# A change to a kernel

A Trainium2 kernel in raw Bass. Each change is traced through the code before it is run; then its result is given, and at the end why.

## The inputs

The reference program's inputs, by name, type and shape:

~~~text
dense_ctx: float32 [2048, 16]
ids: int32 [2048, 40]
tbl_0: float32 [125000, 64]
tbl_1: float32 [1000, 64]
tbl_2: float32 [12500, 64]
tbl_3: float32 [1000, 64]
tbl_4: float32 [125000, 64]
tbl_5: float32 [1250, 64]
tbl_6: float32 [125000, 64]
tbl_7: float32 [1250, 64]
tbl_8: float32 [1000, 64]
tbl_9: float32 [1000, 64]
tbl_10: float32 [1000, 64]
tbl_11: float32 [1000, 64]
tbl_12: float32 [1000, 64]
tbl_13: float32 [1000, 64]
tbl_14: float32 [1000, 64]
tbl_15: float32 [1250, 64]
tbl_16: float32 [1250, 64]
tbl_17: float32 [12500, 64]
tbl_18: float32 [1000, 64]
tbl_19: float32 [1000, 64]
tbl_20: float32 [1250, 64]
tbl_21: float32 [1000, 64]
tbl_22: float32 [1000, 64]
tbl_23: float32 [1250, 64]
tbl_24: float32 [12500, 64]
tbl_25: float32 [12500, 64]
tbl_26: float32 [12500, 64]
tbl_27: float32 [1250, 64]
tbl_28: float32 [1000, 64]
tbl_29: float32 [1000, 64]
tbl_30: float32 [12500, 64]
tbl_31: float32 [1250, 64]
tbl_32: float32 [12500, 64]
tbl_33: float32 [1250, 64]
tbl_34: float32 [1250, 64]
tbl_35: float32 [1250, 64]
tbl_36: float32 [1250, 64]
tbl_37: float32 [1250, 64]
tbl_38: float32 [1250, 64]
tbl_39: float32 [1250, 64]
W_top1: float32 [796, 512]
b_top1: float32 [512]
W_top2: float32 [512, 256]
b_top2: float32 [256]
W_top3: float32 [256, 1]
L0_rec_W: float32 [780, 64, 64]
~~~

## The kernel

This version passes the check below. Lines that stand in the diff are not repeated here, as marked.

~~~python
import concourse.bass as bass
from concourse import mybir
from contextlib import ExitStack
BATCH, FIELDS, DIM = 2048, 40, 64
PAIRS = FIELDS * (FIELDS - 1) // 2
DENSE, H1, H2 = 16, 512, 256
VOCAB = [125000, 1000, 12500, 1000, 125000, 1250, 125000, 1250, 1000, 1000, 1000, 1000, 1000, 1000, 1000,
         1250, 1250, 12500, 1000, 1000, 1250, 1000, 1000, 1250, 12500, 12500, 12500, 1250, 1000, 1000,
         12500, 1250, 12500, 1250, 1250, 1250, 1250, 1250, 1250, 1250]
P = 128
CB = 512
# ... lines 12 to 86 stand in the diff
    with ctx:
        def sb(name, shape, dt=f32):
# ... lines 89 to 105 stand in the diff
        b1s = sb("b1s", [P, M1])
        b2s = sb("b2s", [P, M2])
        ident = sb("ident", [P, P])
        band = sb("band", [P, 62])
        u = ctx.enter_context(nc.psum_tensor("u", [P, UBUF, 2, CB], f32))
        zacc = ctx.enter_context(nc.psum_tensor("zacc", [P, CB], f32))
        tacc = ctx.enter_context(nc.psum_tensor("tacc", [P, CB], f32))
# ... lines 113 to 125 stand in the diff
        sums_done = sem("sums_done")
        z_copied = sem("z_copied")
        top_ready = sem("top_ready")
# ... lines 129 to 161 stand in the diff
            pool.wait_ge(ident_made, 1)
            pool.affine_select(out=ident[:, :], in_=ident[:, :], compare_op=ALU.not_equal, fill=1.0, base=0,
                               pattern=[[-1, P]], channel_multiplier=1).then_inc(ident_made, 1)
            pool.wait_ge(index_loaded, 16)
            def gather_chunk(c):
                if not (isinstance(c, int) and c == 0):
                    for i in range(GRING):
                        pool.wait_ge(rows_gathered[i], c * (T // GRING * 2 * SUB * 16))
                pool.tensor_copy(index_now[:, :], index[:, bass.ds(c * SUB * FIELDS, SUB * FIELDS)]
# ... lines 171 to 182 stand in the diff
                            col = s * FIELDS + f
                            pool.indirect_dma_start(
                                out=gathered[:, t % GRING, s, e * DIM:(e + 1) * DIM], out_offset=None,
                                in_=tables[f],
                                in_offset=bass.IndirectOffsetOnAxis(
                                    ap=index_now[:, col:col + 1].bitcast(u32), axis=0),
                            ).then_inc(rows_gathered[t % GRING], 16)
# ... lines 190 to 218 stand in the diff
                    act.wait_ge(top_ready, (c - 1) * TOP_GROUPS + M1)
                rows = DENSE_ROW if g == ZG - 1 else P
                nc.scalar.activation(z[0:rows, g, :], zacc[0:rows, :], ACT.Copy).then_inc(z_copied, 1)
                if g == 0:
                    act.dma_start(z[DENSE_ROW:LASTK, ZG - 1, :],
                                  dense[:, bass.ds(c * CB, CB)]).then_inc(dense_loaded, 16)
            def copy_top(c, item):
                layer, m, _, _ = item
                done = {1: 0, 2: M1, 3: M1 + M2}[layer] + m
                act.wait_ge(top_ready, c * TOP_GROUPS + done + 1)
                if layer == 1:
                    ins = nc.scalar.activation(h1[:, m, :], tacc[:, :], ACT.Relu, bias=b1s[:, m:m + 1])
# ... lines 231 to 260 stand in the diff
                    copy_top(CHUNKS - 1, item)
        @block.vector
        def _(dve):
            dve.memset(band[:, :], 0.0).then_inc(band_made, 1)
# ... lines 265 to 289 stand in the diff
            def transpose_step(c, ahead, i, b):
                for h in (0, 1):
                    t = 2 * i + h
                    turns = (c + ahead) * (T // GRING) + t // GRING + 1
                    pe.wait_ge(rows_gathered[t % GRING], turns * (2 * SUB * 16))
                    for s in range(SUB):
# ... lines 296 to 344 stand in the diff
                    rows = LASTK if q == ZG - 1 else P
                    last = nc.tensor.matmul(tacc[:, :], w1s[0:rows, q, m * P:(m + 1) * P], z[0:rows, q, :],
                                            start=(q == 0), stop=end)
                elif layer == 2:
                    last = nc.tensor.matmul(tacc[:, :], w2s[:, q, m * P:(m + 1) * P], h1[:, q, :],
                                            start=(q == 0), stop=end)
                else:
                    last = nc.tensor.matmul(tacc[0:1, :], w3s[:, q:q + 1], h2[:, q, :], start=(q == 0), stop=end)
                if end:
# ... lines 354 to 396 stand in the diff
    from concourse.bass_utils import run_bass_kernel_spmd
    nc = bacc.Bacc("TRN2", target_bir_lowering=False, num_devices=1)
    arrays = {}
    def given(name, a):
        a = np.ascontiguousarray(a)
        arrays[name] = a
        return nc.dram_tensor(name, a.shape, mybir.dt.from_np(a.dtype), kind="ExternalInput").ap()
    ids = np.asarray(inputs["ids"])
# ... lines 405 to 433 stand in the diff
~~~

## The check

Each version is built for the chip and then run in the instruction-level simulator with its race detector on. The run must end, and the outputs must be finite and agree with the reference within bounds. A version can fail by a data race, a semaphore race, a deadlock, NaN or inf, wrong values, a read of memory that it has not written, or a refusal by the build. The simulator fills memory that was never written with NaN and refuses most reads of bytes that still belong to an earlier tile. The race detector takes semaphore waits and drains, with what follows from them, as order. Queue order serves between TensorE's matmuls and transposes, except in the row-tile case below; on another engine it does not order a compute instruction's write after an earlier compute instruction's read, whatever the distance. It also counts as data races, when nothing orders them, two engines on one PSUM bank and 32-partition quadrant, reads included; two matmuls from different row tiles of one tiling mode into one bank and quadrant; and two Pool instructions in which different Q7 cores both read or both write the same 16 partitions, the cores being counted from each operand's start partition. A wait on an engine's compute instruction covers its earlier compute instructions. Most reads of SBUF or PSUM bytes last written under another tensor's name are refused, padding included.

## Change 1, to the kernel above

~~~diff
--- before.py
+++ after.py
@@ -12,75 +12,115 @@
 CHUNKS = BATCH // CB
 SUB = CB // P
 T = FIELDS // 2
-def step_list():
-    out = []
-    for k in range(T):
-        if k % 2:
-            out.append(("half", k - 1, None))
-        out += [("full", k, t) for t in range(k + 1, T)]
-    return out
-STEPS = step_list()
-N = len(STEPS)
-LAST_OF_K = {k: max(n for n, s in enumerate(STEPS)
-                    if (s[0] == "full" and s[1] == k) or (s[0] == "half" and s[1] + 1 == k)) for k in range(T)}
-FIRST_OF_K = {k: (min(n for n, s in enumerate(STEPS) if (s[0] == "full" and s[1] == k) or
-                      (s[0] == "half" and s[1] + 1 == k))) for k in range(T)}
+def step_list(blocks):
+    steps, visits = [], []
+    for lo, hi in blocks:
+        for k in range(hi):
+            first = len(steps)
+            if k % 2 and k > lo:
+                steps.append((len(visits), k - 1, None))
+                visits[-1][2] = first
+            steps += [(len(visits), k, t) for t in range(max(lo, k + 1), hi)]
+            visits.append([k, first, len(steps) - 1])
+    return steps, visits
+N = T * T // 2
 ZSTEPS = 32
 ZG = -(-N // ZSTEPS)
 DENSE_ROW = 96
 LASTK = DENSE_ROW + DENSE
+WS = 5
+WSLOTS = N // WS
+WRING = 4
+RAWRING = 2
+WCOLS = 2 * P
+XRING = 4
+GRING = 4
+PRING = 4
+UBUF = 3
+TSTEPS = T // 2
+LAG = 2
+M1, M2 = H1 // P, H2 // P
+TOP_GROUPS = M1 + M2 + 1
+TOP_AT = 2
+BATCHES = N // 2
 def z_place(n, h):
     g = n // ZSTEPS
     s = 2 * (n - g * ZSTEPS) + h
     ways = 3 if g == ZG - 1 else 4
     return g, s % ways, s // ways
-def z_rows():
-    def pair(i, j):
-        return i * FIELDS - i * (i + 1) // 2 + (j - i - 1)
-    out = []
-    for n, (kind, k, t) in enumerate(STEPS):
-        for h in (0, 1):
-            g, c, q = z_place(n, h)
-            row = g * P + 32 * c + 2 * q
-            if kind == "full":
-                out += [(row + e, pair(2 * k + h, 2 * t + e)) for e in (0, 1)]
-            else:
-                out.append((row + 1, pair(2 * (k + h), 2 * (k + h) + 1)))
-    return out
-WS = 10
-WSLOTS = N // WS
-WRING = 4
-XRING = 4
-GRING = 4
-PRING = 4
-UBUF = 3
-TSTEPS = T // 2
-TAT = [12 + 19 * i for i in range(TSTEPS)]
-LAG = 2
-M1, M2 = H1 // P, H2 // P
-TOP_AT = 2
-BATCHES = N // 2
-def top_items():
-    return ([(1, m, q, q == ZG - 1) for m in range(M1) for q in range(ZG)] +
-            [(2, m, q, q == M1 - 1) for m in range(M2) for q in range(M1)] +
-            [(3, 0, q, q == M2 - 1) for q in range(M2)])
-TOPS = top_items()
-TOP_GROUPS = M1 + M2 + 1
-def chunk_order(top, prefetch):
-    out = []
-    tops = list(TOPS) if top else []
-    for n in range(N):
-        if n >= TOP_AT and tops:
-            out.append(("top", tops.pop(0)))
-        out.append(("pairs", n))
-        if prefetch and n in TAT:
-            out.append(("transpose", TAT.index(n)))
-        if n % 2 and n >= LAG + 1:
-            out.append(("sum", (n - 1 - LAG) // 2))
-    out += [("sum", j) for j in range((N - LAG) // 2, BATCHES)]
-    return out
-def pair_tower(nc, ids, tables, w_pairs, dense, w1, b1, w2, b2, w3, y):
-    f32, i32, u32 = mybir.dt.float32, mybir.dt.int32, mybir.dt.uint32
+def pair(i, j):
+    return i * FIELDS - i * (i + 1) // 2 + (j - i - 1)
+TOPS = ([(1, m, q, q == ZG - 1) for m in range(M1) for q in range(ZG)] +
+        [(2, m, q, q == M1 - 1) for m in range(M2) for q in range(M1)] +
+        [(3, 0, q, q == M2 - 1) for q in range(M2)])
+class Plan:
+    def __init__(self, first, prefetch):
+        self.first = first
+        self.steps, self.visits = step_list([(0, 4), (4, 8), (8, 12), (12, T)] if first else [(0, T)])
+        assert len(self.steps) == N and len(self.visits) % XRING == 0
+        where = {s[1:]: n for n, s in enumerate(step_list([(0, T)])[0])}
+        self.image = [where[s[1:]] for s in self.steps]
+        out = []
+        tops = [] if first else list(TOPS)
+        own = 0
+        staged = 0 if first else 2
+        split = 0
+        later = []
+        ahead = [84 + 12 * i if first else 12 + 19 * i for i in range(TSTEPS)]
+        def need(t):
+            nonlocal own
+            while first and own <= t // 2:
+                out.append(("transpose", 0, own))
+                own += 1
+        for n, (v, k, t) in enumerate(self.steps):
+            need(k + 1 if t is None else t)
+            while later and later[0][0] <= n:
+                out.append(later.pop(0)[1])
+            while staged < len(self.visits) and self.visits[max(staged - 2, 0)][1] <= n and (
+                    not first or self.visits[staged][0] // 2 < own):
+                out.append(("stage", 0, staged))
+                later.append((n if staged <= v + 1 else n + 2, ("spread", 0, staged)))
+                staged += 1
+            while later and later[0][0] <= n:
+                out.append(later.pop(0)[1])
+            while first and split < WSLOTS and (split - WRING + 1) * WS <= n:
+                out.append(("split", split))
+                split += 1
+            if n >= TOP_AT and tops:
+                out.append(("top", tops.pop(0)))
+            out.append(("pairs", n))
+            if prefetch and n in ahead:
+                out.append(("transpose", 1, ahead.index(n)))
+            if n % 2 and n >= LAG + 1:
+                out.append(("sum", (n - 1 - LAG) // 2))
+        assert staged == len(self.visits) and not later
+        out += [("sum", j) for j in range((N - LAG) // 2, BATCHES)]
+        if prefetch:
+            out += [("stage", 1, 0), ("stage", 1, 1), ("spread", 1, 0), ("spread", 1, 1)]
+        out.append(("last z",))
+        self.order = out
+        uses = [o for o in out if o[0] in ("pairs", "transpose")]
+        self.buffer = {o: i % UBUF for i, o in enumerate(uses)}
+        self.before = {o: uses[i - UBUF] if i >= UBUF else None for i, o in enumerate(uses)}
+    def z_rows(self):
+        out = []
+        for n, (_, k, t) in enumerate(self.steps):
+            for h in (0, 1):
+                g, c, q = z_place(n, h)
+                row = g * P + 32 * c + 2 * q
+                if t is None:
+                    out.append((row + 1, pair(2 * (k + h), 2 * (k + h) + 1)))
+                else:
+                    out += [(row + e, pair(2 * k + h, 2 * t + e)) for e in (0, 1)]
+        return out
+FIRST, MIDDLE, LAST = Plan(True, True), Plan(False, True), Plan(False, False)
+def visits_before(c):
+    if isinstance(c, int) and c == 0:
+        return 0
+    return len(FIRST.visits) + (c - 1) * T
+def pair_tower(nc, ids, tables, w_pairs, dense, w1_first, w1_rest, b1, w2, b2, w3, y):
+    f32, f32r = mybir.dt.float32, mybir.dt.float32r
+    i32, u32 = mybir.dt.int32, mybir.dt.uint32
     ALU = mybir.AluOpType
     ACT = mybir.ActivationFunctionType
     ctx = ExitStack()
@@ -89,17 +129,20 @@
             return ctx.enter_context(nc.sbuf_tensor(name, shape, dt))
         def sem(name):
             return ctx.enter_context(nc.semaphore(name))
+        w_split = nc.dram_tensor("w_split", (P, N * WCOLS), f32, kind="Internal").ap()
+        weights = sb("weights", [P, WRING, WS * WCOLS], f32r)
+        staged = sb("staged", [P, XRING, 2, 2, CB], f32r)
         index = sb("index", [P, CHUNKS * SUB * FIELDS], i32)
         index_now = sb("index_now", [P, SUB * FIELDS], i32)
         gathered = sb("gathered", [P, GRING, SUB, 2 * DIM])
         emb = sb("emb", [P, 2 * T, CB])
-        staged = sb("staged", [P, XRING, CB])
-        weights = sb("weights", [P, WRING, WS * P])
         prod = sb("prod", [P, PRING, 2, CB])
         z = sb("z", [P, ZG, CB])
-        h1 = sb("h1", [P, M1, CB])
-        h2 = sb("h2", [P, M2, CB])
-        ysb = sb("ysb", [1, BATCH])
+        hidden = sb("hidden", [P, (M1 + M2) * CB])
+        h1 = hidden[:, 0:M1 * CB].rearrange("p (m n) -> p m n", m=M1)
+        h2 = hidden[:, M1 * CB:(M1 + M2) * CB].rearrange("p (m n) -> p m n", m=M2)
+        raw = hidden[:, 0:RAWRING * WS * WCOLS].rearrange("p (r n) -> p r n", r=RAWRING)
+        ysb = sb("ysb", [1, CB])
         w1s = sb("w1s", [P, ZG, H1])
         w2s = sb("w2s", [P, M1, H2])
         w3s = sb("w3s", [P, M2])
@@ -113,13 +156,20 @@
         index_loaded = sem("index_loaded")
         index_copied = sem("index_copied")
         small_loaded = sem("small_loaded")
+        w1_loaded = sem("w1_loaded")
         dense_loaded = sem("dense_loaded")
         ident_made = sem("ident_made")
         band_made = sem("band_made")
+        raw_loaded = [sem(f"raw_loaded{i}") for i in range(RAWRING)]
+        high_ready = sem("high_ready")
+        split_ready = sem("split_ready")
+        w_stored = [sem(f"w_stored{i}") for i in range(WRING)]
         w_loaded = [sem(f"w_loaded{i}") for i in range(WRING)]
         rows_gathered = [sem(f"rows_gathered{i}") for i in range(GRING)]
         rows_transposed = sem("rows_transposed")
         emb_ready = sem("emb_ready")
+        x_high = sem("x_high")
+        x_low = sem("x_low")
         staged_ready = sem("staged_ready")
         u_ready = sem("u_ready")
         prod_ready = sem("prod_ready")
@@ -129,33 +179,53 @@
         top_copied = sem("top_copied")
         out_stored = sem("out_stored")
         block = ctx.enter_context(nc.Block())
-        def emb_base(c, chunks_ahead):
+        def emb_base(c, ahead):
             if isinstance(c, int):
-                return (c + chunks_ahead) % 2 * T
-            return (c - 1) * T if chunks_ahead else (2 - c) * T
-        def chunks(engine, body, prologue=None):
-            body(0, top=False, prefetch=True)
+                return (c + ahead) % 2 * T
+            return (c - 1) * T if ahead else (2 - c) * T
+        def alone(engine, c):
+            if not isinstance(c, int):
+                engine.nop(nofuse=True)
+        def chunks(engine, body):
+            body(0, FIRST)
             with engine.Fori(1, CHUNKS - 1) as c:
-                body(c, top=True, prefetch=True)
-            body(CHUNKS - 1, top=True, prefetch=False)
+                body(c, MIDDLE)
+            body(CHUNKS - 1, LAST)
         @block.sync
         def _(sp):
             sp.dma_start(index[:, :], ids[:, :]).then_inc(index_loaded, 16)
-            sp.dma_start(w1s[:, :, :], w1).then_inc(small_loaded, 16)
+            def load_raw(s):
+                if s >= RAWRING:
+                    sp.wait_ge(split_ready, s - RAWRING + 1)
+                for r in range(WS):
+                    at = FIRST.image[s * WS + r] * WCOLS
+                    for half in (0, 1):
+                        sp.dma_start(raw[half * DIM:(half + 1) * DIM, s % RAWRING, r * WCOLS:(r + 1) * WCOLS],
+                                     w_pairs[:, at:at + WCOLS]).then_inc(raw_loaded[s % RAWRING], 16)
+            for s in range(RAWRING):
+                load_raw(s)
             sp.dma_start(w2s[:, :, :], w2).then_inc(small_loaded, 16)
             sp.dma_start(w3s[:, :], w3).then_inc(small_loaded, 16)
             sp.dma_start(b1s[:, :], b1).then_inc(small_loaded, 16)
             sp.dma_start(b2s[:, :], b2).then_inc(small_loaded, 16)
-            def body(c, top, prefetch):
+            sp.dma_start(w1s[:, :, :], w1_first).then_inc(w1_loaded, 16)
+            for s in range(WSLOTS):
+                sp.wait_ge(split_ready, s + 1)
+                for r in range(WS):
+                    at = FIRST.image[s * WS + r] * WCOLS
+                    sp.dma_start(w_split[:, at:at + WCOLS], weights[:, s % WRING, r * WCOLS:(r + 1) * WCOLS].bitcast(f32)
+                                 ).then_inc(w_stored[s % WRING], 16)
+                if s + RAWRING < WSLOTS:
+                    load_raw(s + RAWRING)
+            for i in range(WRING):
+                sp.wait_ge(w_stored[i], WSLOTS // WRING * WS * 16)
+            def load(c):
                 for s in range(WSLOTS):
-                    if not (isinstance(c, int) and c * WSLOTS + s < WRING):
-                        sp.wait_ge(u_ready, c * N + (s - WRING + 1) * WS)
-                    sp.dma_start(weights[:, s % WRING, :],
-                                 w_pairs[:, s * WS * P:(s + 1) * WS * P]).then_inc(w_loaded[s % WRING], 16)
-            chunks(sp, body)
-            sp.wait_ge(top_copied, CHUNKS * TOP_GROUPS)
-            sp.dma_start(y, ysb[:, :]).then_inc(out_stored, 16)
-            sp.wait_ge(out_stored, 16)
+                    sp.wait_ge(u_ready, c * N + (s - WRING + 1) * WS)
+                    sp.dma_start(weights[:, s % WRING, :].bitcast(f32),
+                                 w_split[:, s * WS * WCOLS:(s + 1) * WS * WCOLS]).then_inc(w_loaded[s % WRING], 16)
+            with sp.Fori(1, CHUNKS) as c:
+                load(c)
         @block.gpsimd
         def _(pool):
             pool.memset(ident[:, :], 0.0).then_inc(ident_made, 1)
@@ -171,12 +241,9 @@
                                  ).then_inc(index_copied, 1)
                 pool.wait_ge(index_copied, c + 1)
                 for t in range(T):
-                    if isinstance(c, int) and c == 0:
-                        if t >= GRING:
-                            pool.wait_ge(rows_transposed, (t - GRING) // 2 + 1)
-                    else:
+                    if not (isinstance(c, int) and c == 0 and t < GRING):
                         pool.wait_ge(rows_transposed, c * TSTEPS + (t - GRING) // 2 + 1)
-                    pool.nop(nofuse=True)
+                    alone(pool, c)
                     for s in range(SUB):
                         for e in (0, 1):
                             f = 2 * t + e
@@ -190,29 +257,49 @@
             gather_chunk(0)
             with pool.Fori(1, CHUNKS) as c:
                 gather_chunk(c)
+        def slot_is_new(c, v):
+            return isinstance(c, int) and c == 0 and v < XRING
+        def staged_slot_free(engine, c, v, plan):
+            if v >= XRING:
+                engine.wait_ge(u_ready, c * N + plan.visits[v - XRING][2] + 1)
+            elif not slot_is_new(c, v):
+                engine.wait_ge(u_ready, (c - 1) * N + last_use(v) + 1)
+        def last_use(v):
+            return max(p.visits[len(p.visits) - XRING + v][2] for p in (FIRST, MIDDLE))
         @block.scalar
         def _(act):
-            act.wait_ge(small_loaded, 5 * 16)
-            def copy_emb(c, ahead, i):
+            def copy_emb(c, ahead, i, plan):
                 act.wait_ge(rows_transposed, (c + ahead) * TSTEPS + i + 1)
                 if not (isinstance(c, int) and c + ahead < 2):
                     act.wait_ge(prod_ready, (c + ahead - 1) * N)
-                act.nop(nofuse=True)
+                alone(act, c)
                 nc.scalar.activation(emb[:, bass.ds(emb_base(c, ahead) + 2 * i, 2), :],
-                                     u[:, t_buffer(ahead, i), :, :], ACT.Copy).then_inc(emb_ready, 1)
-            def t_buffer(ahead, i):
-                return PRE_U[i] if not ahead else BODY_U[("transpose", i)]
-            def stage(c, ahead, k):
+                                     u[:, plan.buffer["transpose", ahead, i], :, :], ACT.Copy).then_inc(emb_ready, 1)
+            def stage(c, ahead, v, plan):
+                k = MIDDLE.visits[v][0] if ahead else plan.visits[v][0]
                 act.wait_ge(emb_ready, (c + ahead) * TSTEPS + k // 2 + 1)
-                if k >= XRING:
-                    act.wait_ge(u_ready, (c + ahead) * N + LAST_OF_K[k - XRING + 1] + 1)
-                elif not (isinstance(c, int) and c + ahead == 0):
-                    before = T - XRING + k
-                    act.wait_ge(u_ready, (c + ahead - 1) * N + LAST_OF_K[min(before + 1, T - 1)] + 1)
-                act.nop(nofuse=True)
-                nc.scalar.activation(staged[:, k % XRING, :],
-                                     emb[:, bass.ds(emb_base(c, ahead) + k, 1), :].rearrange("p o n -> p (o n)"),
-                                     ACT.Copy).then_inc(staged_ready, 1)
+                staged_slot_free(act, c + ahead, v, plan)
+                alone(act, c)
+                for e in (0, 1):
+                    x = emb[e * DIM:(e + 1) * DIM, bass.ds(emb_base(c, ahead) + k, 1), :].rearrange("p o n -> p (o n)")
+                    for half in (0, 1):
+                        ins = nc.scalar.activation(staged[half * DIM:(half + 1) * DIM, v % XRING, e, 0, :], x,
+                                                   ACT.Copy)
+                ins.then_inc(x_high, 1)
+            def spread(c, ahead, v):
+                act.wait_ge(x_low, visits_before(c + ahead) + v + 1)
+                for e in (0, 1):
+                    low = staged[:, v % XRING, e, 1, :]
+                    ins = nc.scalar.activation(low[(1 - e) * DIM:(2 - e) * DIM, :],
+                                               low[e * DIM:(e + 1) * DIM, :].bitcast(f32), ACT.Copy)
+                ins.then_inc(staged_ready, 1)
+            def split_high(s):
+                act.wait_ge(raw_loaded[s % RAWRING], (s // RAWRING + 1) * 2 * WS * 16)
+                if s >= WRING:
+                    act.wait_ge(u_ready, (s - WRING + 1) * WS)
+                    act.wait_ge(w_stored[s % WRING], s // WRING * WS * 16)
+                nc.scalar.activation(weights[:, s % WRING, :], raw[:, s % RAWRING, :], ACT.Copy
+                                     ).then_inc(high_ready, 1)
             def copy_z(c, g):
                 act.wait_ge(sums_done, c * BATCHES + min((g + 1) * ZSTEPS // 2, BATCHES))
                 if g == 0 and not (isinstance(c, int) and c == 0):
@@ -231,30 +318,31 @@
                 elif layer == 2:
                     ins = nc.scalar.activation(h2[:, m, :], tacc[:, :], ACT.Relu, bias=b2s[:, m:m + 1])
                 else:
-                    act.nop(nofuse=True)
-                    ins = nc.scalar.activation(ysb[0:1, bass.ds(c * CB, CB)], tacc[0:1, :], ACT.Copy)
+                    ins = nc.scalar.activation(ysb[0:1, :], tacc[0:1, :], ACT.Copy)
                 ins.then_inc(top_copied, 1)
-            for i in range(TSTEPS):
-                copy_emb(0, 0, i)
-            stage(0, 0, 0)
-            stage(0, 0, 1)
-            def body(c, top, prefetch):
-                for kind, x in chunk_order(top, prefetch):
-                    if kind == "pairs":
-                        for k in range(2, T):
-                            if x == FIRST_OF_K[k - 1]:
-                                stage(c, 0, k)
-                    elif kind == "transpose":
-                        copy_emb(c, 1, x)
-                    elif kind == "sum":
-                        if (x + 1) * 2 % ZSTEPS == 0:
-                            copy_z(c, (x + 1) * 2 // ZSTEPS - 1)
-                    elif x[3]:
-                        copy_top(c - 1, x)
-                if prefetch:
-                    stage(c, 1, 0)
-                    stage(c, 1, 1)
-                copy_z(c, ZG - 1)
+                if layer == 3:
+                    act.wait_ge(top_copied, (c + 1) * TOP_GROUPS)
+                    act.dma_start(y[:, bass.ds(c * CB, CB)], ysb[0:1, :]).then_inc(out_stored, 16)
+                    act.wait_ge(out_stored, (c + 1) * 16)
+            def body(c, plan):
+                for o in plan.order:
+                    if o[0] == "transpose":
+                        copy_emb(c, o[1], o[2], plan)
+                    elif o[0] == "stage":
+                        stage(c, o[1], o[2], plan)
+                    elif o[0] == "spread":
+                        spread(c, o[1], o[2])
+                    elif o[0] == "split":
+                        split_high(o[1])
+                    elif o[0] == "sum" and (o[1] + 1) * 2 % ZSTEPS == 0:
+                        copy_z(c, (o[1] + 1) * 2 // ZSTEPS - 1)
+                    elif o[0] == "last z":
+                        copy_z(c, ZG - 1)
+                    elif o[0] == "top" and o[1][3]:
+                        copy_top(c - 1, o[1])
+                        if o[1][0] == 1 and o[1][1] == M1 - 1 and plan is MIDDLE:
+                            act.dma_start(w1s[:, :, :], w1_rest).then_inc(w1_loaded, 16)
+            act.wait_ge(small_loaded, 4 * 16)
             chunks(act, body)
             for item in TOPS:
                 if item[3]:
@@ -265,25 +353,45 @@
             dve.wait_ge(band_made, 1)
             dve.memset(band[0:DIM, 30:31], 1.0).then_inc(band_made, 1)
             dve.memset(band[DIM:P, 31:32], 1.0).then_inc(band_made, 1)
-            def body(c, top, prefetch):
-                for n, (kind, k, t) in enumerate(STEPS):
-                    if n == 0:
-                        dve.wait_ge(emb_ready, (c + 1) * TSTEPS)
-                    dve.wait_ge(u_ready, c * N + n + 1)
-                    if not (isinstance(c, int) and c * N + n < PRING):
-                        dve.wait_ge(sums_done, c * BATCHES + (n - PRING) // 2 + 1)
-                    if not isinstance(c, int):
-                        dve.nop(nofuse=True)
-                    b = BODY_U[("pairs", n)]
-                    e0 = emb_base(c, 0)
-                    if kind == "full":
-                        x_t = emb[:, bass.ds(e0 + t, 1), :].broadcast_to([P, 2, CB])
-                        nc.vector.tensor_tensor(prod[:, n % PRING, :, :], u[:, b, :, :], x_t,
-                                                ALU.mult).then_inc(prod_ready, 1)
-                    else:
-                        nc.vector.tensor_tensor(prod[DIM:P, n % PRING, :, :], u[DIM:P, b, :, :],
-                                                emb[DIM:P, bass.ds(e0 + k, 2), :],
-                                                ALU.mult).then_inc(prod_ready, 1)
+            def low_parts(c, ahead, v, plan):
+                k = MIDDLE.visits[v][0] if ahead else plan.visits[v][0]
+                dve.wait_ge(x_high, visits_before(c + ahead) + v + 1)
+                alone(dve, c)
+                for e in (0, 1):
+                    own = slice(e * DIM, (e + 1) * DIM)
+                    x = emb[own, bass.ds(emb_base(c, ahead) + k, 1), :].rearrange("p o n -> p (o n)")
+                    ins = nc.vector.tensor_tensor(staged[own, v % XRING, e, 1, :], x,
+                                                  staged[own, v % XRING, e, 0, :].bitcast(f32), ALU.subtract)
+                ins.then_inc(x_low, 1)
+            def split_low(s):
+                dve.wait_ge(high_ready, s + 1)
+                w = weights[DIM:P, s % WRING, :]
+                nc.vector.tensor_tensor(w, raw[DIM:P, s % RAWRING, :], w.bitcast(f32), ALU.subtract
+                                        ).then_inc(split_ready, 1)
+            def multiply(c, n, plan):
+                _, k, t = plan.steps[n]
+                if plan is FIRST:
+                    dve.wait_ge(emb_ready, (k + 1 if t is None else t) // 2 + 1)
+                elif n == 0:
+                    dve.wait_ge(emb_ready, (c + 1) * TSTEPS)
+                dve.wait_ge(u_ready, c * N + n + 1)
+                if not (isinstance(c, int) and c * N + n < PRING):
+                    dve.wait_ge(sums_done, c * BATCHES + (n - PRING) // 2 + 1)
+                alone(dve, c)
+                if t is None:
+                    x = emb[:, bass.ds(emb_base(c, 0) + k, 2), :]
+                else:
+                    x = emb[:, bass.ds(emb_base(c, 0) + t, 1), :].broadcast_to([P, 2, CB])
+                nc.vector.tensor_tensor(prod[:, n % PRING, :, :], u[:, plan.buffer["pairs", n], :, :], x,
+                                        ALU.mult).then_inc(prod_ready, 1)
+            def body(c, plan):
+                for o in plan.order:
+                    if o[0] == "stage":
+                        low_parts(c, o[1], o[2], plan)
+                    elif o[0] == "split":
+                        split_low(o[1])
+                    elif o[0] == "pairs":
+                        multiply(c, o[1], plan)
             chunks(dve, body)
         @block.tensor
         def _(pe):
@@ -296,49 +404,46 @@
                         last = nc.tensor.transpose(u[:, b, h, s * P:(s + 1) * P],
                                                    gathered[:, t % GRING, s, :], ident[:, :])
                 last.then_inc(rows_transposed, 1)
-            def pair_step(c, n, b):
-                kind, k, t = STEPS[n]
+            def pair_step(c, n, plan):
+                v, k, t = plan.steps[n]
+                s = n // WS
                 if n % WS == 0:
-                    s = n // WS
-                    pe.wait_ge(w_loaded[s % WRING], (c * (WSLOTS // WRING) + s // WRING + 1) * 16)
-                w0 = n % WS * P
-                w = weights[:, n // WS % WRING, w0:w0 + P]
-                if n == FIRST_OF_K[k + (kind == "half")] or n == 0:
-                    pe.wait_ge(staged_ready, c * T + k + (kind == "half") + 1)
-                if kind == "half":
-                    pe.nop(nofuse=True)
+                    if plan is FIRST:
+                        pe.wait_ge(split_ready, s + 1)
+                    else:
+                        pe.wait_ge(w_loaded[s % WRING], ((c - 1) * (WSLOTS // WRING) + s // WRING + 1) * 16)
+                if n == plan.visits[v][1] or n == 0:
+                    pe.wait_ge(staged_ready, visits_before(c) + v + 1)
                 for h in (0, 1):
-                    if kind == "full":
-                        last = nc.tensor.matmul(u[:, b, h, :], w[h * DIM:(h + 1) * DIM, :],
-                                                staged[h * DIM:(h + 1) * DIM, k % XRING, :], start=True, stop=True)
-                    else:
-                        last = nc.tensor.matmul(u[DIM:P, b, h, :], w[0:DIM, h * DIM:(h + 1) * DIM],
-                                                staged[0:DIM, (k + h) % XRING, :], start=True, stop=True)
+                    w0 = (n % WS * 2 + h) * P
+                    w = weights[:, s % WRING, w0:w0 + P]
+                    x = staged[:, (v if t is not None else v - 1 + h) % XRING, h if t is not None else 0, :, :]
+                    for part in (0, 1):
+                        last = nc.tensor.matmul(u[:, plan.buffer["pairs", n], h, :], w, x[:, part, :],
+                                                start=(part == 0), stop=(part == 1))
                 last.then_inc(u_ready, 1)
             def sum_step(c, j):
                 pe.wait_ge(prod_ready, c * N + 2 * j + 2)
                 if j % (ZSTEPS // 2) == 0 and not (isinstance(c, int) and c == 0 and j == 0):
                     pe.wait_ge(z_copied, c * ZG + j // (ZSTEPS // 2))
-                if STEPS[2 * j][0] == "half":
-                    pe.nop(nofuse=True)
                 for n in (2 * j, 2 * j + 1):
                     for h in (0, 1):
                         g, cg, q = z_place(n, h)
-                        lo = 0 if STEPS[n][0] == "full" else DIM
-                        ends = [s for s in range(2 * g * ZSTEPS, min(2 * (g + 1) * ZSTEPS, 2 * N))
-                                if z_place(s // 2, s % 2)[1] == cg]
-                        last = nc.tensor.matmul(zacc[32 * cg:32 * cg + 32, :], band[lo:P, 30 - 2 * q:62 - 2 * q],
-                                                prod[lo:P, n % PRING, h, :], start=(q == 0),
-                                                stop=(2 * n + h == ends[-1]))
+                        end = not any(z_place(s // 2, s % 2)[:2] == (g, cg) for s in range(2 * n + h + 1, 2 * N))
+                        last = nc.tensor.matmul(zacc[32 * cg:32 * cg + 32, :], band[:, 30 - 2 * q:62 - 2 * q],
+                                                prod[:, n % PRING, h, :], start=(q == 0), stop=end)
                 last.then_inc(sums_done, 1)
             def top_step(c, item):
                 layer, m, q, end = item
                 if q == 0:
                     group = {1: 0, 2: M1, 3: M1 + M2}[layer] + m
                     if not (isinstance(c, int) and c == 0 and group == 0):
-                        pe.wait_ge(top_copied, c * TOP_GROUPS + group)
+                        if isinstance(c, int) or group:
+                            pe.wait_ge(top_copied, c * TOP_GROUPS + group)
                 if layer == 1 and m == 0:
                     pe.wait_ge(z_copied, c * ZG + q + 1)
+                    if q == 0:
+                        pe.wait_ge(w1_loaded, (min(c, 2) + 1) * 16 if isinstance(c, int) else (c + 1) * 16)
                     if q == ZG - 1:
                         pe.wait_ge(dense_loaded, (c + 1) * 16)
                 if layer == 1:
@@ -354,43 +459,31 @@
                     last.then_inc(top_ready, 1)
             pe.wait_ge(ident_made, 2)
             pe.wait_ge(band_made, 3)
-            pe.wait_ge(small_loaded, 5 * 16)
-            for i in range(TSTEPS):
-                if i >= UBUF:
-                    pe.wait_ge(emb_ready, i - UBUF + 1)
-                transpose_step(0, 0, i, PRE_U[i])
-            def body(c, top, prefetch):
-                order = chunk_order(top, prefetch)
-                uses = [o for o in order if o[0] in ("pairs", "transpose")]
-                for o in order:
-                    if o in uses:
-                        at = uses.index(o)
-                        if at == 0:
+            pe.wait_ge(small_loaded, 4 * 16)
+            def body(c, plan):
+                begun = False
+                for o in plan.order:
+                    if o[0] in ("pairs", "transpose"):
+                        if not begun and plan is not FIRST:
                             pe.wait_ge(emb_ready, (c + 1) * TSTEPS)
-                            if not (isinstance(c, int) and c == 0):
-                                pe.wait_ge(prod_ready, c * N)
-                        before = [p for p in uses[:at] if BODY_U[p] == BODY_U[o]]
-                        if before:
-                            kind, x = before[-1]
-                            if kind == "pairs":
-                                pe.wait_ge(prod_ready, c * N + x + 1)
+                            pe.wait_ge(prod_ready, c * N)
+                        begun = True
+                        if plan.before[o]:
+                            if plan.before[o][0] == "pairs":
+                                pe.wait_ge(prod_ready, c * N + plan.before[o][1] + 1)
                             else:
-                                pe.wait_ge(emb_ready, (c + 1) * TSTEPS + x + 1)
+                                pe.wait_ge(emb_ready, (c + plan.before[o][1]) * TSTEPS + plan.before[o][2] + 1)
                     if o[0] == "pairs":
-                        pair_step(c, o[1], BODY_U[o])
+                        pair_step(c, o[1], plan)
                     elif o[0] == "transpose":
-                        transpose_step(c, 1, o[1], BODY_U[o])
+                        transpose_step(c, o[1], o[2], plan.buffer[o])
                     elif o[0] == "sum":
                         sum_step(c, o[1])
-                    else:
+                    elif o[0] == "top":
                         top_step(c - 1, o[1])
             chunks(pe, body)
             for item in TOPS:
                 top_step(CHUNKS - 1, item)
-def _uses(prefetch):
-    return [o for o in chunk_order(False, prefetch) if o[0] in ("pairs", "transpose")]
-BODY_U = {o: i % UBUF for i, o in enumerate(_uses(True))}
-PRE_U = [i % UBUF for i in range(TSTEPS)]
 def kernel(**inputs):
     import numpy as np
     import concourse.bacc as bacc
@@ -405,29 +498,29 @@
     ids = given("ids", ids.reshape(CHUNKS * SUB, P, FIELDS).transpose(1, 0, 2).reshape(P, -1))
     tables = [given(f"tbl_{f}", np.asarray(inputs[f"tbl_{f}"])) for f in range(FIELDS)]
     w = np.asarray(inputs["L0_rec_W"])
-    def pair(i, j):
-        return i * FIELDS - i * (i + 1) // 2 + (j - i - 1)
-    w_pairs = np.zeros((P, N, P), w.dtype)
-    for n, (kind, k, t) in enumerate(STEPS):
+    w_pairs = np.zeros((DIM, N, 2, P), w.dtype)
+    for n, (_, k, t) in enumerate(MIDDLE.steps):
         for h in (0, 1):
-            if kind == "full":
+            if t is None:
+                w_pairs[:, n, h, DIM:] = w[pair(2 * (k + h), 2 * (k + h) + 1)]
+            else:
                 for e in (0, 1):
-                    w_pairs[h * DIM:(h + 1) * DIM, n, e * DIM:(e + 1) * DIM] = w[pair(2 * k + h, 2 * t + e)]
-            else:
-                w_pairs[0:DIM, n, h * DIM:(h + 1) * DIM] = w[pair(2 * (k + h), 2 * (k + h) + 1)]
-    w_pairs = given("w_pairs", w_pairs.reshape(P, N * P))
+                    w_pairs[:, n, h, e * DIM:(e + 1) * DIM] = w[pair(2 * k + h, 2 * t + e)]
+    w_pairs = given("w_pairs", w_pairs.reshape(DIM, N * WCOLS))
     top1 = np.asarray(inputs["W_top1"])
-    w1 = np.zeros((ZG * P, H1), top1.dtype)
-    for row, p in z_rows():
-        w1[row] = top1[p]
-    w1[(ZG - 1) * P + DENSE_ROW:(ZG - 1) * P + LASTK] = top1[PAIRS:]
-    w1 = given("w_top1", w1.reshape(ZG, P, H1).transpose(1, 0, 2))
+    w1 = []
+    for name, plan in (("w_top1_first", FIRST), ("w_top1_rest", MIDDLE)):
+        rows = np.zeros((ZG * P, H1), top1.dtype)
+        for row, p in plan.z_rows():
+            rows[row] = top1[p]
+        rows[(ZG - 1) * P + DENSE_ROW:(ZG - 1) * P + LASTK] = top1[PAIRS:]
+        w1.append(given(name, rows.reshape(ZG, P, H1).transpose(1, 0, 2)))
     w2 = given("w_top2", np.asarray(inputs["W_top2"]).reshape(M1, P, H2).transpose(1, 0, 2))
     w3 = given("w_top3", np.asarray(inputs["W_top3"]).reshape(M2, P).T)
     b1 = given("b_top1", np.asarray(inputs["b_top1"]).reshape(M1, P).T)
     b2 = given("b_top2", np.asarray(inputs["b_top2"]).reshape(M2, P).T)
     dense = given("dense", np.asarray(inputs["dense_ctx"]).T)
     y = nc.dram_tensor("y", (BATCH, 1), mybir.dt.float32, kind="ExternalOutput").ap()
-    pair_tower(nc, ids, tables, w_pairs, dense, w1, b1, w2, b2, w3, y.rearrange("b o -> o b"))
+    pair_tower(nc, ids, tables, w_pairs, dense, w1[0], w1[1], b1, w2, b2, w3, y.rearrange("b o -> o b"))
     r = run_bass_kernel_spmd(nc, [arrays], core_ids=[0])
     return r.results[0]["y"]
~~~

### Trace

1. Hunks in order.
 - Constants: `Plan` replaces the step list. FIRST has four blocks, MIDDLE and LAST have one. `WS` becomes 5.
 - Tensors: `w_split` in DRAM; f32r `weights` and `staged`; `hidden`, which holds h1, h2 and raw; a smaller `ysb`.
 - Semaphores: w1_loaded, raw_loaded, high_ready, split_ready, w_stored, x_high, x_low.
 - SP: loads raw weights, stores the split image, then reloads it per chunk.
 - Pool: simplified ring wait.
 - Act: stage, spread, split_high, y stores, w1 reload.
 - DVE: low_parts, split_low, full-width multiply.
 - PE: two K=128 matmuls per half, a new wait for w1, changed waits for tacc and the u buffers.
 - Host: new weight layouts.

2. Does SBUF fit? Bytes per partition:
 - weights 20480, staged 32768, index 2560, index_now 640, gathered 8192, emb 81920, prod 16384
 - z 14336, hidden 12288, ysb 2048, w1s 14336, w2s 4096, small tables 32, ident 512, band 248

 The sum is 210840. The Trainium skill's SBUF page gives about 208 KiB usable, so about 2,000 bytes remain. PSUM is 6 banks for u plus two, which is 8. raw needs 2*1280 = 2560 columns of hidden's 3072.

3. Are the steps counted correctly? Block sizes are 8, 24, 40 and 128, sum 200 = N. Visits are 4+8+12+20 = 44, and 44 % 4 = 0. `visits[-1][2] = first` extends the even visit to the half step that reads slot v-1. Visit 0 has steps 0..2 and its last use becomes 3. The last visit of each block holds only its half step, so none is empty.

4. Can a staged slot be overwritten early, or can staging deadlock?
 - Visit 4 is emitted at n=6 (`visits[2][1]`) and waits u_ready >= 3+1. That is an earlier step.
 - Its spread falls due at n=8, which is its first use, and `later` is popped before ("pairs", 8).
 - In general visit v-4's last use is at most visit v-3's first step, which precedes the emission point.
 - MIDDLE stages visit 2 at n=0 and waits (c-1)*200+last_use(2)+1 = c*200. This is met by the previous body.
 - Across chunks `visits_before` gives 0, 44, 64, 84, all multiples of 4, so slots continue.

5. Is staged fully written and ordered? Act writes high parts into both halves for e=0,1, then x_high. DVE waits x_high and writes low into its own half. Act waits x_low, copies low to the other half, then staged_ready. PE waits visits_before(c)+v+1 at the visit's first step. Inputs of the subtract start on the same partition. A later stage write follows PE's u_ready, which follows the spread and so DVE's reads.

6. The weight split.
 - Slot 0: Act waits raw_loaded[0] >= 160, ten DMAs of 16, and increments high_ready. DVE waits for it and rewrites partitions 64:128 as raw minus high, then split_ready.
 - Slot 4, at n=5: Act waits u_ready >= 5 and w_stored[0] >= 80. These cover PE's reads and the five stores; the stores follow split_ready.
 - Slot 39: raw_loaded[1] >= 20*160 = 3200.
 - `load_raw(s + RAWRING)` waits split_ready >= s+1, after both raw readers.
 - Each semaphore's next round is issued only after its former full count was observed, so no mixed count can satisfy a wait.

7. Does the reload race? SP first waits 800 on each w_stored, so the DRAM image has landed. At c=1, s=0 it waits u_ready >= 185, and slot 0's last steps are 180..184. PE waits ((1-1)*10+0+1)*16 = 16. The image index maps FIRST's order to MIDDLE's, as does the host's w_pairs.

8. Does h1 overwrite raw while it is read? h1's first write waits top_ready, after PE consumed every split slot of chunk 0; split_ready covers DVE and, through high_ready, Act. Both are views of one tensor name, `hidden`.

9. emb. Own transposes need `t // 2`; by n=79 own is 10, and prefetch begins at 84, so emb_ready counts 1..10 and then 11..20. At chunk 2, half 0 is rewritten after prod_ready >= 200. DVE's low_parts precede that on DVE, and Act's stage reads precede those through x_high. FIRST's multiply waits for the exact t; `need` has already forced its transpose.

10. u and tacc.
 - u: each use waits for the use three back. In MIDDLE and LAST the first use waits prod_ready c*200 and emb_ready (c+1)*10, which covers former tenants.
 - tacc: with loop c the group 0 wait is dropped. At loop c=2 is Act's layer 3 copy finished? The 38 top items run at n=2..39. emb_ready 30 comes from an Act copy at n=183 of the former body, later on Act, and PE waits on it before pairs 0. Closed. LAST waits 14.

11. w1. SP posts 16, and the loop's Act loads make 32 and 48. The waits are 16, 32, then 48 for chunks 2 and 3. Each reload follows top_ready of layer 1's last group, so PE has stopped reading.

12. Do engines wait on later entries of the plan? DVE step 6 needs sum 1, emitted at n=5. PE sum 16 needs z_copied 1; Act's copy_z(0) sits at sum 15. Tail stages wait for finished pairs, and z group 6 follows sum 99. No cycle appears. Pool at c=1, t=0 waits rows_transposed >= 9, which frees slots 0 and 1.

13. Values. K=128 yields (Whi+Wlo)(xhi+xlo). Half steps have zero columns 0:64, so the added u rows are zero, multiply finite emb, and meet zero w1 rows. FIRST has its own w1. ysb is stored and out_stored awaited before reuse.

14. Operand legality. Both matmul operands are f32r; Act and DVE write f32r. The reload is a DMA through `.bitcast(f32)` on HWDGE, so no cast is asked, which the skill's DMA page would restrict to GpSimd. Whether the builder insists that a compute instruction round f32r data is not stated by the Trainium skill; the bytes were rounded before storage.

15. No ordering or value fault was found. The riskiest access is the DMA reload of f32r weights: `sp.wait_ge(w_stored[i], ...)` and the u_ready wait close its order, and the builder's view of it, together with the narrow SBUF margin, is the residual doubt. The forecast is a pass, with a build refusal as the chief alternative.

Verdict before the run: it passes the check (chance of passing: 73 in 100).

### Result

The version passed the check.

## Why change 1 passed

A near version deadlocked:

~~~text
DeadlockException: Deadlock detected!
simulate(): machine quiescent with 43 timeline(s) still parked — deadlock:
  core 0 I-1215: parked on SemWait { wait: SyncWait { sync_type: semaphore, id: 123, ant_name: Some("rows_transposed"), wait_mode: sem_ge_imm, wait_value: Some(5), wait_reg: None }, receive_overhead_ns: 8 }
  core 0 I-181: parked on SemWait { wait: SyncWait { sync_type: semaphore, id: 110, ant_name: Some("split_ready"), wait_mode: sem_ge_imm, wait_value: Some(7), wait_reg: None }, receive_overhead_ns: 0 }
[cut]
~~~

From that version to this one:

~~~diff
--- before.py
+++ after.py
@@ -67,4 +67,5 @@
         split = 0
         later = []
+        ahead = [84 + 12 * i if first else 12 + 19 * i for i in range(TSTEPS)]
         def need(t):
             nonlocal own
@@ -89,6 +90,6 @@
                 out.append(("top", tops.pop(0)))
             out.append(("pairs", n))
-            if prefetch and n % 19 == 12 and n // 19 < TSTEPS:
-                out.append(("transpose", 1, n // 19))
+            if prefetch and n in ahead:
+                out.append(("transpose", 1, ahead.index(n)))
             if n % 2 and n >= LAG + 1:
                 out.append(("sum", (n - 1 - LAG) // 2))
~~~

The riskiest place is where chunk 1's transposes sit in FIRST's PE order. The fresh line `84 + 12 * i if first` puts them at n = 84 to 192. `need(...)` has emitted chunk 0's transposes by then; the last, for t = 18, comes at n = 78.

The near version emitted `("transpose", 1, 0)` at n = 12, after only four own transposes (0 to 3). That transpose waits in `transpose_step` for `turns` = 6, so rows_gathered[0] >= 768. Pool gathers chunk 0 in full before chunk 1. At t = 12 it waits `c * TSTEPS + (t - GRING) // 2 + 1` = 5, the printed rows_transposed value. PE, stuck earlier in its own order, never runs the fifth.

Act is likely held at `copy_emb` for rows_transposed >= 11. It has split slots 0 to 5, since slot 6 falls due at n = 15. SP therefore stays at split_ready >= 7, the second printed wait. The PE and Act parkings are likely; the message is cut.

The deciding rule comes from the code: PE, Act and DVE each follow one plan order, and a prefetch placed before the work that frees its ring cannot be satisfied. On this version Pool needs at most 10 own transposes to begin chunk 1's first gathers, all before n = 84.

The trace in hindsight. Step 9 decided it in part: "by n=79 own is 10, and prefetch begins at 84" is the protecting fact, but it was used only for emb_ready counts. Step 12's "No cycle appears" tested Pool at c=1, t=0, yet did not follow PE's rows_gathered wait on chunk 1 against Pool's wait on chunk 0's transposes, so the real danger was closed without being named. The recounts agree: 210840 bytes, 200 steps, 44 visits, 3200, 800, 185. The pass settles step 14's doubt about the builder and the f32r reload, and step 2's narrow margin. It says nothing about a run on the chip.

To carry over. When a plan mixes a chunk's own ring transfers with prefetches for the next chunk, check that every own consumer step the gatherer still needs is emitted before the first prefetch that waits on the next chunk's rows.
